# A change to a kernel

A Trainium2 kernel in raw Bass. Each change is traced through the code before it is run; then its result is given, and at the end why.

## The inputs

From the reference program:

~~~python
kernel_name = 'mk_conv_attn_hybrid_d2_conv_nchw128_1196d4'
~~~

The reference program's inputs, by name, type and shape:

~~~text
x: float32 [4, 128, 64, 64]
L0_conv_w_reduce: float32 [32, 128]
L0_conv_b_reduce: float32 [32]
L0_conv_w_span: float32 [392, 32]
L0_conv_b_span: float32 [392]
L1_attn_w_qkv: float32 [384, 128]
L1_attn_w_proj: float32 [128, 128]
L1_attn_b_proj: float32 [128]
L1_ffn_sigma: float32 [16]
L1_ffn_phi: float32 [4096, 16]
L1_ffn_M_u: float32 [4, 3, 128, 128]
L1_ffn_M_phi_plus: float32 [4, 16, 128, 128]
L1_ffn_M_phi_minus: float32 [4, 16, 128, 128]
L1_ffn_log_weights: float32 [4]
L1_ffn_gumbel: float32 [4]
~~~

## The kernel

This version passes the check below. Parts that the changes do not touch are left out, as marked.

~~~python
from contextlib import ExitStack
import concourse.bass as bass
from concourse import mybir
F32 = mybir.dt.float32
F16 = mybir.dt.float16
I32 = mybir.dt.int32
ALU = mybir.AluOpType
ACT = mybir.ActivationFunctionType
AX = mybir.AxisListType
P = 128
B = 4
IMG = 64
T = IMG * IMG
CH = 512
NCH = T // CH
ROWS = CH // IMG
KS = 7
DIL = 2
PAD = 6
GC = 8
CG = P // GC
CR = 32
TAPS = KS * KS
PW = IMG + 2 * PAD
POOL_TAPS = 4
PE_TAPS = KS - POOL_TAPS
PROD_ROWS = 4
KROWS = 3 * CR + 2
RED_SCALE = 256.0
SPAN_SCALE = 4096.0
GN_CH = 4
GN_EPS = 1e-5
LN_EPS = 1e-5
HEADS = 4
HD = P // HEADS
WIN = 64
NW = CH // WIN
NPAIR = NW // 2
NEG = -10000.0
NK = 16
NE = 4
AR = 3
HALF = T // 2
NGRP = HALF // CH
DFT_N = 384
BINS = DFT_N // 2
DB = DFT_N // P
PIECES = HALF // P
SEG = 2 * P
SEGS_N = HALF // SEG
FILT_SCALE = 128.0
U_SCALE = 32.0
MAGIC = 1.5 * 2.0 ** 23
PI = 3.141592653589793
SIN = (-1.0 / 6, 1.0 / 120, -1.0 / 5040, 1.0 / 362880, -1.0 / 39916800)
VK = 3 * NK
PLANE = 16 * VK * 2
F_RI = 2 * PLANE
F_HL = 2 * F_RI
F_BIN = 2 * F_HL
PIECE = 2 * B * P
U_HL = PIECES * PIECE
U_RI = 2 * U_HL
U_BIN = 2 * U_RI
GROUPS = ((4, 4, 16, 4, 0), (2, 2, 8, 8, 1), (1, 1, 4, 16, 2), (0, 1, 2, 16, 3))
def program(nc, x, w_reduce, b_reduce, w_span, b_span, w_qkv, w_proj, b_proj,
# ... lines 67 to 69 left out
    filt = nc.dram_tensor("filt", [BINS, F_BIN], F16, kind="Internal").ap()
    ufreq = nc.dram_tensor("ufreq", [BINS, U_BIN], F16, kind="Internal").ap()
    dft = nc.dram_tensor("dft", [P, DFT_N + DB * SEG], F32, kind="Internal").ap()
    mats = nc.dram_tensor("mats", [NE, P, NK * 2 * P], F32, kind="Internal").ap()
    spill = nc.dram_tensor("spill", [P, B, T], F32, kind="Internal").ap()
    top = ExitStack()
    with top:
        def sb(name, shape, dt=F32, on=top):
            return on.enter_context(nc.sbuf_tensor(name, shape, dt))
        def ps(name, shape, on):
            return on.enter_context(nc.psum_tensor(name, shape, F32))
        def sem(name):
            return top.enter_context(nc.semaphore(name))
# ... lines 83 to 94 left out
        X = sb("X", [P, B, T], on=stX)
        x_in = sem("x_in")
        st0 = ExitStack()
        with st0:
# ... lines 99 to 147 left out
            with nc.Block() as block:
# ... lines 149 to 199 left out
                def _(pe):
# ... lines 201 to 218 left out
                    for n in range(8):
# ... lines 220 to 223 left out
                        for j in range(3):
                            first = j + s
                            last = nc.tensor.matmul(psF[0:BINS // 2, n % 4, 0:8 * VK],
                                                    wave[:, j, wh * BINS + ri:(wh + 1) * BINS:2],
                                                    h_n[:, first:first + 15:2], start=(j == 0), stop=(j == 2))
                        last.then_inc(filt_mm, 1)
                @block.scalar
                def _(act):
# ... lines 232 to 235 left out
                    for n in range(8):
# ... lines 237 to 241 left out
                        nc.scalar.activation(filt_v[:, wh, 0, 1, s, span, 1 - ri], src, ACT.Copy,
                                             scale=-1.0 if ri else 1.0).then_inc(filt_hi, 1)
                    act.wait_ge(v0, 4)
                    nc.scalar.activation(gate_t[:, 2], gate_t[:, 1], ACT.Exp).then_inc(expd, 1)
# ... lines 246 to 250 left out
                def _(dve):
                    made = [0]
                    def chain(ins):
                        made[0] += 1
                        ins.then_inc(h_zero, 1)
                        dve.wait_ge(h_zero, made[0])
                    n = [0]
                    def link(ins):
                        n[0] += 1
                        ins.then_inc(v0, 1)
                        dve.wait_ge(v0, n[0])
# ... lines 262 to 292 left out
                    for n_ in range(8):
# ... lines 294 to 299 left out
                        nc.vector.scalar_tensor_tensor(out=filt_v[:, wh, 1, 1, s, span, 1 - ri], in0=src,
                                                       scalar=-1.0 if ri else 1.0,
                                                       in1=filt_v[:, wh, 0, 1, s, span, 1 - ri], op0=ALU.mult,
                                                       op1=ALU.subtract).then_inc(filt_lo, 1)
# ... lines 304 to 328 left out
        with st1:
# ... lines 330 to 380 left out
            ADDS = KS - 1
            SUMMED = KS * PE_TAPS + POOL_TAPS
            EARLY = PE_TAPS * 5
            LATE = SUMMED - EARLY
            ADD_AT = 2 * PE_TAPS + 8
            with nc.Block() as block:
                @block.sync
                def _(sp):
                    for n in range(3):
                        sp.dma_start(wr_raw[n * CR:(n + 1) * CR], w_reduce).then_inc(cw_in, 16)
                        sp.dma_start(bred[n * CR:(n + 1) * CR, 0:1], b_reduce.rearrange("(c a) -> c a", a=1)).then_inc(cw_in, 16)
                        sp.dma_start(ws_raw[:, :, n], w_span.rearrange("(t r) o -> r t o", r=98)).then_inc(cw_in, 16)
                    sp.dma_start(ws32[3 * CR:KROWS, :], bass.AP(b_span.tensor, 0, [[0, 2], [1, GC * TAPS]])).then_inc(cw_in, 16)
                @block.gpsimd
                def _(pool):
# ... lines 396 to 406 left out
                    for b in range(B):
                        with pool.Fori(0, NCH, 1) as c:
                            g = b * NCH + c
                            for i in range(1, KS):
                                pool.wait_ge(mul, KS + (g * KS + i) * KS + POOL_TAPS)
                                if i == 1:
                                    pool.wait_ge(summed, (g + 1) * SUMMED)
                                else:
                                    pool.wait_ge(pool_added, (g + 1) * ADDS + i - 1)
                                nc.gpsimd.tensor_tensor(sums[:], prod[:, 0] if i == 1 else sums[:], prod[:, i % PROD_ROWS],
                                                        ALU.add).then_inc(pool_added, 1)
                @block.tensor
                def _(pe):
# ... lines 420 to 438 left out
                    def sum_up(g, m):
                        if m < KS * PE_TAPS:
                            i, j = m // PE_TAPS, m % PE_TAPS
                            operand = direct[:, i, j]
                            pe.wait_ge(mul, KS + (g * KS + i) * KS + POOL_TAPS + j + 1)
                        else:
                            operand = sums[:, m - KS * PE_TAPS]
                            pe.wait_ge(pool_added, ADDS + (g + 1) * ADDS)
                        if m == 0:
                            pe.wait_ge(x_added, g + 1)
                        nc.tensor.matmul(psI[:], ident[:], operand.rearrange("p r w -> p (r w)"), start=(m == 0),
                                         stop=(m == SUMMED - 1), skip_group_check=True).then_inc(summed, 1)
                    def chunk(b, c, after_another):
                        g = b * NCH + c
                        for t in range(TAPS):
                            pe.wait_ge(mul, g * TAPS + t + 1)
                            nc.tensor.matmul(taps_ps[:, t % KS], tapw[:, t], red[:, bass.ts(c, CH)],
                                             start=True, stop=True, skip_group_check=True).then_inc(kern, 1)
                            n = t // 2 if t % 2 else (SUMMED - 1 if t == TAPS - 1 else None)
                            if n is None:
                                continue
# ... lines 460 to 496 left out
                def _(dve):
# ... lines 498 to 500 left out
                    def link(ins):
                        n[0] += 1
                        ins.then_inc(v1, 1)
                        dve.wait_ge(v1, n[0])
# ... lines 505 to 558 left out
                    def add_involution(g, b, c):
                        dve.wait_ge(summed, (g + 2) * SUMMED)
                        xv = X[:, b, bass.ts(c, CH)]
                        nc.vector.scalar_tensor_tensor(out=xv, in0=psI[:], scalar=span_m[:, 2:3], in1=xv, op0=ALU.mult,
                                                       op1=ALU.add).then_inc(x_added, 1)
                    def chunk(b, c, before):
                        g = b * NCH + c
                        for i in range(KS):
                            if i != 3:
                                dve.wait_ge(pool_added, g * ADDS + i + PROD_ROWS if i < 3 else
                                            (g + 1) * ADDS + max(i - PROD_ROWS, 1))
                            for j in range(KS):
                                t = i * KS + j
                                if t == ADD_AT and before:
                                    add_involution(*before)
                                if j == POOL_TAPS:
                                    dve.wait_ge(summed, g * SUMMED + (i + 1) * PE_TAPS)
                                dve.wait_ge(kern, g * TAPS + t + 1)
                                dst = prod[:, i % PROD_ROWS, j] if j < POOL_TAPS else direct[:, i, j - POOL_TAPS]
                                at = (c * ROWS + i * DIL) * PW + j * DIL
                                shifted = bass.AP(xpad, at, [[PW * PW, P], [PW, ROWS], [1, IMG]])
                                nc.vector.tensor_tensor(dst, taps_ps[:, j].rearrange("p (r w) -> p r w", w=IMG), shifted,
                                                        ALU.mult).then_inc(mul, 1)
                    for b in range(B):
# ... lines 583 to 588 left out
                        dve.wait_ge(xpad_ready, b + 1)
                        chunk(b, 0, (b * NCH - 1, b - 1, NCH - 1) if b else None)
                        with dve.Fori(1, NCH, 1) as c:
                            chunk(b, c, (b * NCH + c - 1, b, c - 1))
                    add_involution(B * NCH - 1, B - 1, NCH - 1)
        SHARED = B * T
        shared = sb("shared", [P, SHARED], on=stX)
        stN = ExitStack()
        XN = sb("XN", [P, B, 2 + T], on=stN)
# ... lines 598 to 600 left out
        def layer_norm(name, matrices):
            st = ExitStack()
            with st:
# ... lines 604 to 618 left out
                with nc.Block() as block:
                    if matrices:
                        @block.sync
                        def _(sp):
                            def load(k):
                                for sign, m in enumerate((m_plus, m_minus)):
                                    sp.dma_start(m_raw[:, k % 2, sign], bass.AP(m.tensor, k * (P * P), [[P, P], [NK * P * P, NE], [1, P]])).then_inc(raw_in[k % 2], 16)
                            load(0)
                            load(1)
                            for k in range(NK):
                                if k >= 2:
                                    sp.wait_ge(raw_used, 2 * (k - 1))
                                    load(k)
                                if k >= 1:
                                    sp.wait_ge(mt_step, k * (2 * NE - 1))
# ... lines 634 to 639 left out
                    def _(pool):
# ... lines 641 to 649 left out
                        if matrices:
                            for k in range(NK):
# ... lines 652 to 655 left out
                                for q in range(2):
                                    nc.gpsimd.tensor_tensor(mt[:, s, :, q], m_raw[:, s, 0], m_raw[:, s, 1],
                                                            ALU.subtract if q else ALU.add).then_inc(raw_used, 1)
                                pool.wait_ge(raw_used, 2 * (k + 1))
                                for e in range(NE):
# ... lines 661 to 667 left out
                    def _(pe):
# ... lines 669 to 671 left out
                        with pe.Fori(0, B, 1) as b:
                            def mean(c):
                                if c >= 3:
                                    pe.wait_ge(centred, 1 + b * NCH + c - 2)
                                else:
                                    pe.wait_ge(centred, 1 + b * NCH)
                                nc.tensor.matmul(psM[:, c % 3], averager[:], X[:, b, c * CH:(c + 1) * CH],
                                                 start=True, stop=True).then_inc(mean_ready, 1)
                            def var(c):
                                pe.wait_ge(squared, b * NCH + c + 1)
                                if c == 0:
                                    pe.wait_ge(rooted, 1 + b)
                                nc.tensor.matmul(psV[:], mean_col[:, c], sq[:, c % 2], start=(c == 0),
                                                 stop=(c == NCH - 1)).then_inc(summed, 1)
# ... lines 686 to 692 left out
                            for c in range(NCH):
                                if c >= 3:
                                    pe.wait_ge(normed, 1 + b * NCH + c - 2)
                                else:
                                    pe.wait_ge(normed, 1 + b * NCH)
                                nc.tensor.matmul(psS[:, c % 3], spread[:, c], rstd, start=True,
                                                 stop=True).then_inc(spread_out, 1)
                    @block.scalar
                    def _(act):
                        act.sem_inc(rooted, 1)
                        with act.Fori(0, B, 1) as b:
                            for c in range(NCH):
                                act.wait_ge(centred, 1 + b * NCH + c + 1)
                                act.wait_ge(summed, 1 + b * NCH + max(c - 1, 0))
                                nc.scalar.activation(sq[:, c % 2], XN[:, b, 2 + c * CH:2 + (c + 1) * CH],
                                                     ACT.Square).then_inc(squared, 1)
                            act.wait_ge(summed, 1 + b * NCH + NCH)
                            act.wait_ge(inverted, 1 + b)
                            nc.scalar.activation(var_sb, psV[:], ACT.Sqrt, bias=eps_col[0:NCH]).then_inc(rooted, 1)
# ... lines 712 to 733 left out
        with st2:
            used = [0]
            def carve(*dims):
                size = 1
                for d in dims:
                    size *= d
                a = used[0]
                used[0] += size
                assert used[0] <= SHARED
                names = "abcdef"[:len(dims)]
                spec = f"p ({' '.join(names)}) -> p {' '.join(names)}"
                return shared[:, a:a + size].rearrange(spec, **dict(zip(names, dims)))
# ... lines 746 to 781 left out
            ALL = B * NCH
            with nc.Block() as block:
# ... lines 784 to 795 left out
                    def windows(c, s, b, at):
                        pool.wait_ge(v_mm, c + 1)
                        src = XN[:, b, bass.ds(2 + at * CH, CH)].rearrange("p (n a t) -> p n a t", a=1, t=WIN)
                        nc.gpsimd.tensor_copy(xs[:, s], src.to_broadcast([P, NW, 2, WIN])).then_inc(chunk_in, 1)
                    def mask_off(c, s):
                        pool.wait_ge(s_out, 2 + c + 1)
                        sc = pr[:, s].rearrange("p n h k -> p (n h) k")
                        nc.gpsimd.tensor_tensor(sc, sc, neg_mask.to_broadcast([P, NPAIR * HEADS, WIN]),
                                                ALU.add).then_inc(masked, 1)
                    def step(b, i, after_another):
                        c = (b * NCH // 2 + i) * 2
                        windows(c, 0, b, i * 2)
                        if after_another:
                            mask_off(c - 1, 1)
                        windows(c + 1, 1, b, i * 2 + 1)
                        mask_off(c, 0)
# ... lines 812 to 817 left out
                def _(pe):
                    pe.sem_inc(v_mm, 2)
                    def queries_keys(c, s):
                        pe.wait_ge(chunk_in, c + 1)
                        pe.wait_ge(y_out, c + 1)
                        pe.wait_ge(o_out, c + 1)
                        nc.tensor.matmul(psO[:, 0], wqkvT[:, 0], xs[:, s, :, 0], start=True, stop=True)
                        nc.tensor.matmul(psO[:, 1], wqkvT[:, 1], xs[:, s, :, 0], start=True, stop=True).then_inc(qk_mm, 1)
# ... lines 826 to 838 left out
                    def values(c, s):
                        pe.wait_ge(pt_out, 2 + c)
                        for w in range(NW):
                            both = xs[:, s, w].rearrange("p a t -> p (a t)")
                            last = nc.tensor.matmul(psV[:, w // 4, (w % 4) * P:(w % 4 + 1) * P], both,
                                                    wqkvT[:, 2], start=True, stop=True)
                        last.then_inc(v_mm, 1)
# ... lines 846 to 863 left out
                    def project(c, s, queried):
                        pe.wait_ge(o_out, 2 + c + 1)
                        pe.wait_ge(q_out, queried)
                        nc.tensor.matmul(psO[:, 0], wprojT[:], at[:, s], start=True, stop=True).then_inc(y_mm, 1)
                    def step(c, after_another, before_another):
# ... lines 869 to 878 left out
                        if before_another:
                            queries_keys(c + 2, 0)
                        project(c, 0, c + 3 if before_another else c + 2)
                    queries_keys(0, 0)
                    step(0, False, True)
# ... lines 884 to 893 left out
                    def queries_out(c, s):
                        act.wait_ge(qk_mm, c + 1)
                        nc.scalar.activation(qs[:, s], psO[:, 0], ACT.Copy, scale=HD ** -0.5).then_inc(q_out, 1)
                    def values_out(c, s):
                        act.wait_ge(v_mm, 2 + c + 1)
                        for j in range(2):
                            half = slice(j * WIN, (j + 1) * WIN)
                            dst = vs[half, s].rearrange("p w (a j c) -> p (w a) j c", a=2, j=2)[:, :, j]
                            src = psV[half].rearrange("p b (w a j c) -> p (b w a) j c", a=2, j=2, c=HD)[:, :, j]
                            last = nc.scalar.activation(dst, src, ACT.Copy)
                        last.then_inc(v_out, 1)
                    def exponentials(c, s):
                        act.wait_ge(shifted_, c + 1)
                        nc.scalar.activation(pr[:, s], pr[:, s], ACT.Exp).then_inc(exped, 1)
                    def heads_out(c, s):
                        act.wait_ge(pt_mm, c + 1)
                        nc.scalar.activation(pT[:, s].rearrange("p a n q -> p a (n q)"), psV[:], ACT.Copy).then_inc(pt_out, 1)
                        act.wait_ge(o_mm, c + 1)
                        nc.scalar.activation(at[:, s], psO[:, 1], ACT.Copy).then_inc(o_out, 1)
                    def step(c, after_another, before_another):
                        if after_another:
                            exponentials(c - 1, 1)
                            heads_out(c - 1, 1)
                        values_out(c, 0)
                        queries_out(c + 1, 1)
                        exponentials(c, 0)
                        heads_out(c, 0)
                        values_out(c + 1, 1)
                        if before_another:
                            queries_out(c + 2, 0)
# ... lines 924 to 931 left out
                def _(dve):
                    dve.sem_inc(y_out, 3)
                    dve.sem_inc(s_out, 2)
                    dve.wait_ge(mask_fill, 6)
                    rows = [pr[:, s].rearrange("p n h k -> p (n h) k") for s in range(2)]
                    def spread_row(v):
                        return v.rearrange("p (m a) -> p m a", a=1).to_broadcast([P, HEADS * NPAIR, WIN])
                    def keys_out(c, s):
                        dve.wait_ge(qk_mm, c + 1)
                        nc.vector.tensor_copy(ks[:, s], psO[:, 1]).then_inc(k_out, 1)
                    def mask(c, s):
                        dve.wait_ge(s_mm, c + 1)
                        src = psS[:, :, s * NPAIR * WIN:(s + 1) * NPAIR * WIN].rearrange("p h (n k) -> p h n k", k=WIN)
                        keep = keep_mask.rearrange("p (a b) k -> p a b k", a=1).to_broadcast([P, HEADS, NPAIR, WIN])
                        nc.vector.tensor_tensor(pr[:, s].rearrange("p n h k -> p h n k"), src, keep,
                                                ALU.mult).then_inc(s_out, 1)
                    def find_maxima(c, s):
                        dve.wait_ge(masked, c + 1)
                        nc.vector.tensor_reduce(red1[:, s, 0], rows[s], AX.X, ALU.max).then_inc(maxed, 1)
                    def shift(c, s):
                        dve.wait_ge(maxed, c + 1)
                        nc.vector.tensor_tensor(rows[s], rows[s], spread_row(red1[:, s, 0]),
                                                ALU.subtract).then_inc(shifted_, 1)
                    def normalise(c, s):
                        dve.wait_ge(exped, c + 1)
                        nc.vector.tensor_reduce(red1[:, s, 1], rows[s], AX.X, ALU.add).then_inc(sumd, 1)
                        dve.wait_ge(sumd, c + 1)
                        nc.vector.reciprocal(red1[:, s, 2], red1[:, s, 1]).then_inc(recd, 1)
                        dve.wait_ge(recd, c + 1)
                        nc.vector.tensor_tensor(rows[s], rows[s], spread_row(red1[:, s, 2]),
                                                ALU.mult).then_inc(probs, 1)
                    def add_projection(c, b, at_chunk):
                        dve.wait_ge(y_mm, c + 1)
                        xv = X[:, b, bass.ts(at_chunk, CH)]
                        nc.vector.scalar_tensor_tensor(out=xv, in0=psO[:, 0], scalar=bproj[:], in1=xv,
                                                       op0=ALU.add, op1=ALU.add).then_inc(y_out, 1)
# ... lines 968 to 983 left out
                    for b in range(B):
                        step(b, 0, (b - 1, NCH - 2) if b else None)
                        with dve.Fori(1, NCH // 2, 1) as i:
                            step(b, i, (b, i * 2 - 2))
                    add_projection(ALL - 2, B - 1, NCH - 2)
                    normalise(ALL - 1, 1)
                    add_projection(ALL - 1, B - 1, NCH - 1)
        layer_norm("ln2", False)
        SEGS = []
        for A in range(NGRP):
            cuts = sorted({0, CH} | {HALF // 2 ** e - A * CH for e in range(NE) if 0 < HALF // 2 ** e - A * CH < CH})
            SEGS.append([(c0, c1, sum(HALF // 2 ** e > A * CH + c0 for e in range(NE))) for c0, c1 in zip(cuts, cuts[1:])])
        st3 = ExitStack()
        with st3:
            RING = 4
            mu = sb("mu", [P, NE, AR, P], on=st3)
            fwd = shared[:, 8 * PIECE:8 * PIECE + DFT_N]
            uT = shared[:, 0:2 * PIECE].rearrange("p (s z) -> p s z", s=2)
            ut = shared[:, 2 * PIECE:(2 + RING) * PIECE].bitcast(F16).rearrange("p (s h z) -> p s h z", s=RING, h=2)
            psA = ps("psA3", [P, 2, CH], st3)
            psU = ps("psU3", [P, 2 * B, P], st3)
            psF = ps("psF3", [P, 2, 2, CH], st3)
            mu_in = sem("mu_in")
            fwd_in = sem("fwd_in")
            mu_ready = sem("mu_ready")
            ar_mm = sem("ar_mm")
            ar_out = sem("ar_out")
            spilled = sem("spilled")
            ut_mm = sem("ut_mm")
            ut_out = sem("ut_out")
            f_mm = sem("f_mm")
            f_hi = sem("f_hi")
            f_lo = sem("f_lo")
            f_stored = [sem(f"f_stored{n}") for n in range(RING)]
            AG = 2 * NGRP
            STEPS = DB * PIECES
            with nc.Block() as block:
                @block.sync
                def _(sp):
                    sp.dma_start(mu[:], m_u.rearrange("i a d e -> d i a e")).then_inc(mu_in, 16)
                    sp.dma_start(fwd[:], dft[:, 0:DFT_N]).then_inc(fwd_in, 16)
                    sp.wait_ge(mu_in, 16)
                    sp.wait_ge(fwd_in, 16)
                    for b in range(B):
                        sp.wait_ge(ar_out, (b + 1) * AG)
                        sp.dma_start(spill[:, b], X[:, b]).then_inc(spilled, 16)
                    for f in range(STEPS):
                        p, d = f // DB, f % DB
                        at = d * (P // 2) * U_BIN + (1 - p % 2) * (U_HL // 2) + (PIECES // 2 - 1 - p // 2) * PIECE
                        sp.wait_ge(f_hi, f + 1)
                        sp.wait_ge(f_lo, f + 1)
                        sp.dma_start(bass.AP(ufreq.tensor, at, [[U_RI, P], [U_HL, 2], [1, PIECE]]), ut[:, f % RING]).then_inc(f_stored[f % RING], 16)
                    for n in range(RING):
                        sp.wait_ge(f_stored[n], 16 * STEPS // RING)
                    sp.wait_ge(spilled, 16 * B)
                @block.tensor
                def _(pe):
                    pe.wait_ge(mu_ready, NE)
                    for b in range(B):
                        for t in range(AG):
                            par, A = t // NGRP, t % NGRP
                            if b * AG + t >= 2:
                                pe.wait_ge(ar_out, b * AG + t - 1)
                            for si, (c0, c1, ne) in enumerate(SEGS[A]):
                                for a in range(AR):
                                    lo = 2 + 2 * (A * CH + c0) + par - a
                                    last = nc.tensor.matmul(psA[:, t % 2, c0:c1], mu[:, ne - 1, a],
                                                            XN[:, b, lo:lo + 2 * (c1 - c0) - 1:2],
                                                            start=(a == 0), stop=(a == AR - 1))
                            last.then_inc(ar_mm, 1)
                    def pieces(p):
                        if p:
                            pe.wait_ge(ut_out, p)
                        for z in range(2 * B):
                            lo = 2 + z // B + SEG * p
                            last = nc.tensor.transpose(psU[:, z], XN[:, z % B, lo:lo + SEG - 1:2], ident[:])
                        last.then_inc(ut_mm, 1)
                    def transform(p):
                        pe.wait_ge(ut_out, p + 1)
                        for d in range(DB):
                            f = DB * p + d
                            if f >= 2:
                                pe.wait_ge(f_hi, f - 1)
                                pe.wait_ge(f_lo, f - 1)
                            for half in range(2):
                                last = nc.tensor.matmul(psF[:, f % 2, half], fwd[:, d * P:(d + 1) * P],
                                                        uT[:, p % 2, half * CH:(half + 1) * CH], start=True, stop=True)
                            last.then_inc(f_mm, 1)
                    pe.wait_ge(fwd_in, 16)
                    pieces(0)
                    for p in range(PIECES):
                        if p + 1 < PIECES:
                            pieces(p + 1)
                        transform(p)
                @block.scalar
                def _(act):
                    def scale(p):
                        act.wait_ge(ut_mm, p + 1)
                        if p >= 2:
                            act.wait_ge(f_mm, DB * (p - 1))
                        nc.scalar.activation(uT[:, p % 2], psU[:].rearrange("p z c -> p (z c)"), ACT.Copy,
                                             scale=U_SCALE).then_inc(ut_out, 1)
                    scale(0)
                    for p in range(PIECES):
                        if p + 1 < PIECES:
                            scale(p + 1)
                        for d in range(DB):
                            f = DB * p + d
                            act.wait_ge(f_mm, f + 1)
                            if f >= RING:
                                act.wait_ge(f_stored[f % RING], 16 * (f // RING))
                            nc.scalar.activation(ut[:, f % RING, 0], psF[:, f % 2].rearrange("p a c -> p (a c)"),
                                                 ACT.Copy).then_inc(f_hi, 1)
                @block.vector
                def _(dve):
                    dve.wait_ge(mu_in, 16)
                    nc.vector.tensor_scalar(mu[:, 0], mu[:, 0], gate[:, 0:1], None, ALU.mult).then_inc(mu_ready, 1)
                    for e in range(1, NE):
                        dve.wait_ge(mu_ready, e)
                        nc.vector.scalar_tensor_tensor(out=mu[:, e], in0=mu[:, e], scalar=gate[:, e:e + 1],
                                                       in1=mu[:, e - 1], op0=ALU.mult, op1=ALU.add).then_inc(mu_ready, 1)
                    for b in range(B):
                        for t in range(AG):
                            par, A = t // NGRP, t % NGRP
                            dve.wait_ge(ar_mm, b * AG + t + 1)
                            lo = 2 * A * CH + par
                            xv = X[:, b, lo:lo + 2 * CH - 1:2]
                            nc.vector.tensor_tensor(xv, psA[:, t % 2], xv, ALU.add).then_inc(ar_out, 1)
                    for f in range(STEPS):
                        dve.wait_ge(f_hi, f + 1)
                        nc.vector.tensor_tensor(ut[:, f % RING, 1], psF[:, f % 2].rearrange("p a c -> p (a c)"),
                                                ut[:, f % RING, 0], ALU.subtract).then_inc(f_lo, 1)
        stN.close()
        stX.close()
        st4 = ExitStack()
        with st4:
            COLS = 2 * 2 * B * 16
            YH = NK * COLS
            Y = sb("Y", [P, 2, 2, NK, COLS], on=st4)
            area = sb("area", [P, 20480], on=st4)
            area16 = area[:].bitcast(F16)
            F = sb("F", [P, 2, 16 * VK * 2], F16, on=st4)
            M = sb("M", [P, 2 * NK, P], on=st4)
            inv = sb("inv4", [P, DB, SEG], on=st4)
            zT = sb("zT", [P, 2, DFT_N], on=st4)
            xo = sb("xo", [P, 4, 2 * SEG], on=st4)
            psC = ps("psC", [P, 2, 2 * CH], st4)
            psZ = ps("psZ", [P, 2, CH], st4)
            psT = ps("psT4", [P, 2, CH], st4)
            inv_in = sem("inv_in")
            m_in = [sem(f"m_in{n}") for n in range(4)]
            u_in = [sem("u_in0"), sem("u_in1")]
            c_mm = sem("c_mm")
            y_out = [sem("y_act"), sem("y_dve")]
            m_used = sem("m_used")
            z_out = sem("z_out")
            t_mm = sem("t_mm")
            t_out = sem("t_out")
            o_mm = sem("o_mm4")
            o_added = sem("o_added")
            xo_in = [sem(f"xo_in{n}") for n in range(4)]
            stored = [sem(f"stored{n}") for n in range(4)]
            UNITS = 8
            PARTS = 8
            class Group:
                def __init__(self, n, chunk, item, loads):
                    self.n = n
                    self.seg0, self.segs, self.pieces, self.bins, self.set = GROUPS[n]
                    self.chunks = BINS // self.bins
                    self.chunk = chunk
                    self.items = 2 * B * self.segs
                    self.item = item
                    self.loads = loads
                    self.rows = 6 * self.pieces
                    wide = self.bins == 16
                    self.slot = 16 * PIECE if wide else 8 * PIECE
                    self.z_at = 16384 if wide else 20480 - self.items * DFT_N
                    self.n_u = 6 if self.pieces in (16, 2) else 12
                    self.n_f = 6 if self.pieces == 2 else 12
                    self.per_load = 16 * (self.n_u + self.n_f)
                def z(self):
                    return area[:, self.z_at:self.z_at + self.items * DFT_N].rearrange("p (x w) -> p x w", w=DFT_N)
            groups = []
            chunk = item = 0
            loads = 0
            for n in range(len(GROUPS)):
                g = Group(n, chunk, item, loads)
                groups.append(g)
                chunk += g.chunks
                item += g.items
                loads += g.chunks // 2 * g.per_load
            CHUNKS, ITEMS = chunk, item
            with nc.Block() as block:
                @block.sync
                def _(sp):
                    def load(g, i, s, first=False):
                        if first and g.n == 2:
                            sp.wait_ge(c_mm, UNITS * g.chunk)
                        elif not (first and g.n == 0):
                            sp.wait_ge(c_mm, UNITS * (g.chunk + i - 1))
                        half = g.pieces // 2
                        from_piece = (PIECES // 2 - half) * PIECE
                        U = area16[:, s * g.slot:s * g.slot + g.bins * PIECE].rearrange("p (w z) -> p w z", z=PIECE)
                        run = g.segs * VK * 2
                        Fs = F[:, s].rearrange("p (w z) -> p w z", z=run)
                        for copy, (u_part, f_part) in enumerate(((0, 0), (0, 1), (1, 0))):
                            for ri in range(2):
                                row = (2 * copy + ri) * g.pieces
                                at = i * (g.bins * U_BIN) + (ri * U_RI + u_part * U_HL + from_piece)
                                if g.n_u == 6:
                                    step = PIECE if half > 1 else U_HL // 2
                                    sp.dma_start(U[row:row + g.pieces], bass.AP(ufreq.tensor, at, [[step, g.pieces], [U_BIN, g.bins], [1, PIECE]])).then_inc(u_in[s], 16)
                                else:
                                    for par in range(2):
                                        sp.dma_start(U[row + par * half:row + (par + 1) * half], bass.AP(ufreq.tensor, at + par * (U_HL // 2), [[PIECE, half], [U_BIN, g.bins], [1, PIECE]])).then_inc(u_in[s], 16)
                                at = i * (g.bins * F_BIN) + (f_part * F_HL + ri * F_RI + (g.seg0 - half + 8) * (VK * 2))
                                if g.n_f == 6:
                                    sp.dma_start(Fs[row:row + 2], bass.AP(filt.tensor, at, [[PLANE + VK * 2, 2], [F_BIN, g.bins], [1, run]])).then_inc(u_in[s], 16)
                                else:
                                    for par in range(2):
                                        sp.dma_start(Fs[row + par * half:row + (par + 1) * half], bass.AP(filt.tensor, at + par * (PLANE + VK * 2), [[VK * 2, half], [F_BIN, g.bins], [1, run]])).then_inc(u_in[s], 16)
                    def load_x(t, g):
                        j = t - g.item // 2
                        b, seg = j // g.segs, g.seg0 + j % g.segs
                        if t >= 4:
                            sp.wait_ge(stored[t % 4], 16 * (t // 4))
                        sp.dma_start(xo[:, t % 4], spill[:, b, seg * 2 * SEG:(seg + 1) * 2 * SEG]).then_inc(xo_in[t % 4], 16)
                    sp.dma_start(inv[:].rearrange("p d r -> p (d r)"), dft[:, DFT_N:]).then_inc(inv_in, 16)
                    sp.wait_ge(inv_in, 16)
                    load(groups[0], 0, 0, True)
                    load(groups[0], 1, 1, True)
                    for g in groups:
                        with sp.Fori(1, g.chunks // 2, 1) as i:
                            load(g, 2 * i, 0)
                            load(g, 2 * i + 1, 1)
                        if g.n < 3:
                            load(groups[g.n + 1], 0, 0, True)
                        if g.n != 1 and g.n < 3:
                            load(groups[g.n + 1], 1, 1)
                        for t in range(g.item // 2, (g.item + g.items) // 2):
                            load_x(t, g)
                        if g.n == 1:
                            sp.wait_ge(t_mm, g.item + g.items)
                            load(groups[2], 1, 1)
                @block.gpsimd
                def _(pool):
                    def load_matrices(g):
                        for c in range(4):
                            if g.n:
                                pool.wait_ge(m_used, 8 + 4 * (g.chunk - 1) + c + 1)
                            cut = slice(c * NK // 2, (c + 1) * NK // 2)
                            pool.dma_start(M[:, cut].rearrange("p m c -> p (m c)"), mats[g.set, :, c * (NK // 2 * P):(c + 1) * (NK // 2 * P)]).then_inc(m_in[c], 16)
                    load_matrices(groups[0])
                    for g in groups:
                        if g.n < 3:
                            load_matrices(groups[g.n + 1])
                        for t in range(g.item // 2, (g.item + g.items) // 2):
                            j = t - g.item // 2
                            b, seg = j // g.segs, g.seg0 + j % g.segs
                            pool.wait_ge(o_added, 2 * (t + 1))
                            pool.dma_start(out_v[:, b, seg * 2 * SEG:(seg + 1) * 2 * SEG], xo[:, t % 4]).then_inc(stored[t % 4], 16)
                    for n in range(4):
                        pool.wait_ge(stored[n], 16 * (ITEMS // 8))
                @block.tensor
                def _(pe):
                    pe.sem_inc(m_used, 8)
                    def conv(g, j, s, u):
                        c = g.chunk + 2 * j + s
                        par, wg = u % 2, u // 2
                        if u == 0:
                            pe.wait_ge(u_in[s], g.loads + (j + 1) * g.per_load)
                        pe.wait_ge(y_out[par], 1 + 4 * c + wg)
                        U = area16[0:g.rows, s * g.slot:s * g.slot + g.bins * PIECE].rearrange("p (w q b c) -> p w q b c", q=2, b=B, c=P)
                        Fs = F[0:g.rows, s].rearrange("p (w f v z) -> p w v f z", w=g.bins, f=g.segs, v=3)
                        n = 2 * g.segs * 2 * NK
                        for wl in range(g.bins // 4):
                            w = wg * (g.bins // 4) + wl
                            for b in range(B):
                                at = (wl * B + b) * n
                                last = nc.tensor.matmul(psC[:, par, at:at + n], U[:, w, par, b], Fs[:, w, 1 - par:3 - par],
                                                        start=True, stop=True, skip_group_check=True)
                        last.then_inc(c_mm, 1)
                    def mixdown(g, j, s, part):
                        c = g.chunk + 2 * j + s
                        if part == 0:
                            for par in range(2):
                                pe.wait_ge(y_out[par], 1 + 4 * c + 4)
                            pe.wait_ge(z_out, c + 1)
                            if g.n:
                                pe.wait_ge(o_added, g.item)
                        if part % 2 == 0:
                            pe.wait_ge(m_in[part // 2], 16 * (g.n + 1))
                        G2 = 2 * g.segs
                        for kq in range(4 * part, 4 * part + 4):
                            k, q = kq // 2, kq % 2
                            at = s * 2 * YH + k * COLS
                            first, across = (at, YH + G2) if q == 0 else (at + YH, G2 - YH)
                            last = nc.tensor.matmul(psZ[:, s, 0:COLS], M[:, kq],
                                                    bass.AP(Y, first, [[4 * YH, P], [across, 2], [2 * G2, B * g.bins], [1, G2]]),
                                                    start=(kq == 0), stop=(kq == 2 * NK - 1), skip_group_check=True)
                        if part % 2:
                            last.then_inc(m_used, 1)
                    def transposes(g, x):
                        if x == 0:
                            pe.wait_ge(z_out, 2 + g.chunk + g.chunks)
                        y = g.item + x
                        if y >= 2:
                            pe.wait_ge(t_out, y - 1)
                        for d in range(DB):
                            last = nc.tensor.transpose(psT[:, y % 2, d * P:(d + 1) * P], g.z()[:, x % 2 * (g.items // 2) + x // 2, d * P:(d + 1) * P], ident[:])
                        last.then_inc(t_mm, 1)
                    def inverse(g, x):
                        y = g.item + x
                        pe.wait_ge(t_out, y + 1)
                        if y >= 2:
                            pe.wait_ge(o_added, y - 1)
                        for d in range(DB):
                            last = nc.tensor.matmul(psZ[:, y % 2, 0:SEG], zT[:, y % 2, d * P:(d + 1) * P], inv[:, d],
                                                    start=(d == 0), stop=(d == DB - 1), skip_group_check=True)
                        last.then_inc(o_mm, 1)
                    pe.wait_ge(inv_in, 16)
                    for g in groups:
                        for u in range(UNITS):
                            conv(g, 0, 0, u)
                        for u in range(UNITS):
                            conv(g, 0, 1, u)
                            if u:
                                mixdown(g, 0, 0, u - 1)
                        with pe.Fori(1, g.chunks // 2, 1) as j:
                            for s in range(2):
                                for u in range(UNITS):
                                    conv(g, j, s, u)
                                    if u:
                                        mixdown(g, j - 1 + s, 1 - s, u - 1)
                                    else:
                                        mixdown(g, j - 1, s, PARTS - 1)
                        mixdown(g, g.chunks // 2 - 1, 0, PARTS - 1)
                        for part in range(PARTS):
                            mixdown(g, g.chunks // 2 - 1, 1, part)
                        transposes(g, 0)
                        for x in range(g.items):
                            if x + 1 < g.items:
                                transposes(g, x + 1)
                            inverse(g, x)
                def filtered(s, par, wg):
                    per = COLS // 4
                    src = psC[:, par].rearrange("p (x k r) -> p k x r", k=NK, r=2)
                    return Y[:, s, par, :, wg * per:(wg + 1) * per].rearrange("p k (x r) -> p k x r", r=2), src
                @block.scalar
                def _(act):
                    act.sem_inc(y_out[0], 1)
                    act.sem_inc(z_out, 2)
                    def filtered_out(g, j, s, wg):
                        c = g.chunk + 2 * j + s
                        act.wait_ge(c_mm, UNITS * c + 2 * wg + 1)
                        if wg == 0:
                            act.wait_ge(m_used, 4 * c + 4)
                        dst, src = filtered(s, 0, wg)
                        nc.scalar.activation(dst, src, ACT.Copy).then_inc(y_out[0], 1)
                    def mixed_out(g, j, s):
                        c = g.chunk + 2 * j + s
                        act.wait_ge(m_used, 8 + 4 * c + 4)
                        n = B * g.segs
                        src = psZ[:, s, 0:COLS].rearrange("p (o w x r) -> p o w x r", o=2, w=g.bins, r=2)
                        for po in range(2):
                            at = g.z_at + po * n * DFT_N + (2 * j + s) * (2 * g.bins)
                            last = nc.scalar.activation(bass.AP(area, at, [[20480, P], [2, g.bins], [DFT_N, n], [1, 2]]),
                                                        src[:, po], ACT.Copy)
                        last.then_inc(z_out, 1)
                    def transposed_out(y):
                        act.wait_ge(t_mm, y + 1)
                        if y >= 2:
                            act.wait_ge(o_mm, y - 1)
                        nc.scalar.activation(zT[:, y % 2], psT[:, y % 2, 0:DFT_N], ACT.Copy).then_inc(t_out, 1)
                    for g in groups:
                        for s in range(2):
                            for wg in range(4):
                                filtered_out(g, 0, s, wg)
                        with act.Fori(1, g.chunks // 2, 1) as j:
                            for s in range(2):
                                filtered_out(g, j, s, 0)
                                mixed_out(g, j - 1, s)
                                for wg in range(1, 4):
                                    filtered_out(g, j, s, wg)
                        for s in range(2):
                            mixed_out(g, g.chunks // 2 - 1, s)
                        for x in range(g.items):
                            transposed_out(g.item + x)
                @block.vector
                def _(dve):
                    dve.sem_inc(y_out[1], 1)
                    def filtered_out(g, j, s, wg):
                        c = g.chunk + 2 * j + s
                        dve.wait_ge(c_mm, UNITS * c + 2 * wg + 2)
                        if wg == 0:
                            dve.wait_ge(m_used, 4 * c + 4)
                        dst, src = filtered(s, 1, wg)
                        nc.vector.tensor_copy(dst, src).then_inc(y_out[1], 1)
                    for g in groups:
                        for s in range(2):
                            for wg in range(4):
                                filtered_out(g, 0, s, wg)
                        with dve.Fori(1, g.chunks // 2, 1) as j:
                            for s in range(2):
                                for wg in range(4):
                                    filtered_out(g, j, s, wg)
                        for x in range(g.items):
                            y = g.item + x
                            t, po = y // 2, y % 2
                            dve.wait_ge(o_mm, y + 1)
                            dve.wait_ge(xo_in[t % 4], 16 * (t // 4 + 1))
                            v = xo[:, t % 4, po::2]
                            nc.vector.tensor_tensor(v, psZ[:, y % 2, 0:SEG], v, ALU.add).then_inc(o_added, 1)
_INS = ['x', 'L0_conv_w_reduce', 'L0_conv_b_reduce', 'L0_conv_w_span', 'L0_conv_b_span', 'L1_attn_w_qkv',
        'L1_attn_w_proj', 'L1_attn_b_proj', 'L1_ffn_sigma', 'L1_ffn_phi', 'L1_ffn_M_u', 'L1_ffn_M_phi_plus',
        'L1_ffn_M_phi_minus', 'L1_ffn_log_weights', 'L1_ffn_gumbel']
def kernel(**inputs):
    import numpy as np
    import concourse.bacc as bacc
    from concourse.bass_utils import run_bass_kernel_spmd
    nc = bacc.Bacc("TRN2", target_bir_lowering=False, num_devices=1)
    arrays, args = {}, []
    for name in _INS:
        a = np.ascontiguousarray(inputs[name])
        arrays[f"in_{name}"] = a
        args.append(nc.dram_tensor(f"in_{name}", a.shape, mybir.dt.from_np(a.dtype), kind="ExternalInput").ap())
    out = nc.dram_tensor("out_x", inputs["x"].shape, F32, kind="ExternalOutput").ap()
    program(nc, *args, out)
    r = run_bass_kernel_spmd(nc, [arrays], core_ids=[0])
    return r.results[0]["out_x"]
~~~

## The check

Each version is built for the chip and then run in the instruction-level simulator with its race detector on. The run must end, and the outputs must be finite and agree with the reference within bounds. A version can fail by a data race, a semaphore race, a deadlock, NaN or inf, wrong values, a read of memory that it has not written, or a refusal by the build. The simulator fills memory that was never written with NaN and refuses most reads of bytes that still belong to an earlier tile.

## Change 1, to the kernel above

~~~diff
--- before.py
+++ after.py
@@ -1142,6 +1142,7 @@
             o_mm = sem("o_mm4")
             o_added = sem("o_added")
             xo_in = [sem(f"xo_in{n}") for n in range(4)]
+            cleared = sem("cleared")
             stored = [sem(f"stored{n}") for n in range(4)]
             UNITS = 8
             PARTS = 8
@@ -1154,7 +1155,7 @@
                     self.items = 2 * B * self.segs
                     self.item = item
                     self.loads = loads
-                    self.rows = 6 * self.pieces
+                    self.rows = P if n == 1 else 6 * self.pieces
                     wide = self.bins == 16
                     self.slot = 16 * PIECE if wide else 8 * PIECE
                     self.z_at = 16384 if wide else 20480 - self.items * DFT_N
@@ -1181,6 +1182,8 @@
                             sp.wait_ge(c_mm, UNITS * g.chunk)
                         elif not (first and g.n == 0):
                             sp.wait_ge(c_mm, UNITS * (g.chunk + i - 1))
+                        if first and g.n == 1:
+                            sp.wait_ge(cleared, 2 + s)
                         half = g.pieces // 2
                         from_piece = (PIECES // 2 - half) * PIECE
                         U = area16[:, s * g.slot:s * g.slot + g.bins * PIECE].rearrange("p (w z) -> p w z", z=PIECE)
@@ -1219,7 +1222,7 @@
                         if g.n < 3:
                             load(groups[g.n + 1], 0, 0, True)
                         if g.n != 1 and g.n < 3:
-                            load(groups[g.n + 1], 1, 1)
+                            load(groups[g.n + 1], 1, 1, g.n == 0)
                         for t in range(g.item // 2, (g.item + g.items) // 2):
                             load_x(t, g)
                         if g.n == 1:
@@ -1234,6 +1237,12 @@
                             cut = slice(c * NK // 2, (c + 1) * NK // 2)
                             pool.dma_start(M[:, cut].rearrange("p m c -> p (m c)"), mats[g.set, :, c * (NK // 2 * P):(c + 1) * (NK // 2 * P)]).then_inc(m_in[c], 16)
                     load_matrices(groups[0])
+                    nc.gpsimd.memset(area[96:P, 0:8192], 0.0).then_inc(cleared, 1)
+                    pool.wait_ge(cleared, 1)
+                    for s in range(2):
+                        pool.wait_ge(c_mm, UNITS * (groups[0].chunks - 1 + s))
+                        nc.gpsimd.memset(F[:, s], 0.0).then_inc(cleared, 1)
+                        pool.wait_ge(cleared, 2 + s)
                     for g in groups:
                         if g.n < 3:
                             load_matrices(groups[g.n + 1])
@@ -1253,6 +1262,8 @@
                         if u == 0:
                             pe.wait_ge(u_in[s], g.loads + (j + 1) * g.per_load)
                         pe.wait_ge(y_out[par], 1 + 4 * c + wg)
+                        if g.n == 1:
+                            pe.wait_ge(cleared, 3)
                         U = area16[0:g.rows, s * g.slot:s * g.slot + g.bins * PIECE].rearrange("p (w q b c) -> p w q b c", q=2, b=B, c=P)
                         Fs = F[0:g.rows, s].rearrange("p (w f v z) -> p w v f z", w=g.bins, f=g.segs, v=3)
                         n = 2 * g.segs * 2 * NK
~~~

### Trace

1. The hunks in order.
- A new semaphore `cleared`.
- `self.rows` becomes 128 for group 1 and stays `6 * self.pieces` for the others.
- SP's `load` waits for `cleared` at 2+s on a first load into group 1.
- The second first-load of group 1 now passes `first=True`.
- The Pool queue gains a memset of `area[96:P, 0:8192]` and two memsets of `F[:, s]`, each counted on `cleared`.
- `conv` waits for `cleared` at 3 in group 1. Its operands `U` and `Fs` there grow to 128 partitions.

2. Group constants. GROUPS gives pieces 16, 8, 4, 2 and bins 4, 8, 16, 16. BINS is 192, so chunks are 48, 24, 12, 12. Original rows are 96, 48, 24, 12. PIECE is 2*4*128 = 1024 fp16 elements. For groups 0 and 1, `self.slot` is 8192 fp16, or 4096 fp32 words of `area`. Slot 0 is words 0..4095 and slot 1 is words 4096..8191.

3. Do the `cleared` counts hold? Pool increments to 1, waits 1, waits `c_mm` at 8*47 = 376, clears `F[:, 0]`, waits 2, waits `c_mm` at 384, clears `F[:, 1]`, waits 3. Each increment is waited for by its own issuer before the next one starts, so values 1, 2, 3 each have one meaning. SP waits 2 for s=0 and 3 for s=1, and PE waits 3. No ambiguous wait is found.

4. Does the F memset race with group 0 reading F? Chunk 46 (s=0) completes its eighth conv unit at `c_mm` = 376, and chunk 47 (s=1) at 384. Each memset follows the last read of its slot. SP's writes for group 1 come after `sp.wait_ge(cleared, 2 + s)`. The DMA writes that filled F for chunks 46 and 47 were awaited by PE through `u_in[s]` before those convs. Ordered.

5. Does `first=True` on the i=1 load change the other wait? For group 1, `first and g.n == 2` is false and `not (first and g.n == 0)` is true, so the wait is `c_mm` at 8*(48+1-1) = 384, as before. With the enclosing `g` equal to group 2, `g.n == 0` is False, so group 3's second load is as it was. Group 2's second load is untouched.

6. Can Pool's new waits block the kernel? They stand before `load_matrices(groups[1])` and before any store. `c_mm` = 384 needs only group 0's convs. Those are interleaved with mixdowns of earlier chunks, which need group 0's M (already issued), ACT and DVE. SP's first loads of group 0 do not wait on `cleared`. Group 0's `load_x` needs no store for t < 4, and its later trips wait for stores that Pool issues after passing its memsets. SP reaches `load_x` after the group 1 loads, which need `cleared` at 3, and that needs only `c_mm` at 384. No cycle.

7. Legality. `area[96:P]` starts at partition 96, spans 32 partitions, and is SBUF fp32; `F[:, s]` is SBUF fp16. Pool memsets SBUF, and both starts are element aligned. K=128 on the matmul is the full array. The area memset touches partitions 96..127 only, where group 0's DMAs (rows 0..95) do not write, and z (words from 20480-32*384 = 8192) begins where it ends. No race.

8. Are the new F rows defined? F per slot has 16*48*2 = 1536 fp16. Group 1's view is w=8 times run 2*48*2 = 192, also 1536. The memset covers all 128 partitions. Later group 1 loads write only rows 0..47 (copy 0..2, ri 0..1, 8 rows each, largest row 40+8). Rows 48..127 of F stay zero through all 24 chunks. Their products vanish only if the U entries are finite.

9. Who writes the new U rows 48..127 of group 1? Its view is `area16[0:128, s*8192 : s*8192 + 8*1024]`, the whole slot, and `conv` uses every w from 0 to 7. Rows 96..127 are zeroed for words 0..8191, which covers both slots. Rows 48..95 are not in the memset; they would have to come from group 0.

10. Does group 0 fill those rows? Its `U` is `area16[:, s*g.slot : s*g.slot + g.bins*PIECE]` with bins 4, so 4096 fp16 per slot. It writes rows 0..95, fp16 0..4095 for s=0 and 8192..12287 for s=1. Group 1 reads fp16 4096..8191 and 12288..16383 as w = 4..7. Rows 48..95 there are written by neither group's loads nor by the memset. In words these are 2048..4095 and 6144..8191. z begins at 8192 in group 0, so ACT does not write them. Nothing in this stage writes these bytes under `area`.

11. What do they hold at the first read? `conv(g, 0, 0, 4)` with wg=2, w=4 is the first to touch them in slot 0. If `area` counts as fresh, the contents are the NaN fill. If they are leftovers of the closed `X`, `shared` or `XN`, they depend on placement. With stack order X, shared, XN, Y (65536 bytes) covers X and `area` begins where `shared` did. Then words 2048..4095 hold `ut`, finite fp16, but words 6144..8191 lie between `ut` (ending at word 6144) and `fwd` (starting at 8192). Those hold older attention data.

12. Is that older data harmless as fp16? The `carve` layout is left out, so its content is not settled. `carve` hands out views of the fp32 `shared`. If arbitrary fp32 values lie there, the low half of each word is mantissa bits, and about one in 32 has the fp16 exponent all ones, which is inf or NaN. A slot has 2048 such words per row over 48 rows. Only special contents such as constants would escape.

13. Does a zero in F save it? A matmul sums over all K rows, and 0 times inf or NaN is NaN. It reaches `psC`, is copied to `Y`, is mixed into `psZ` and z, and is transposed into group 1's output. No later wait or clear intervenes.

14. Weighing. The synchronisation is sound, and F is fully zeroed. The clear of `area` assumes group 0 filled rows 48..95 across the slot, but group 0 fills only half of each slot. The forecast is NaN in group 1's convolution. A less likely form is a refused stale read, and a small chance remains that the leftovers are all finite.

Verdict before the run: it produces NaN or inf (chance of passing: 12 in 100).

### Result

The version read memory that it had not written, or went out of bounds.

~~~text
RuntimeError: Attempt to read data for sbuf tensor area (id: 56) accessed memory that's potentially conflicting with
  - shared (line 78, 
~~~

## Trying a fix

Step 10 found it: the refused read of `area` (id 56) fits group 1's w = 4..7, rows 48..95, still owned by `shared` (line 78, where the message is cut). The repair must write words 2048..4095 and 6144..8191 there, beside group 0's live loads.

~~~diff
--- before.py
+++ after.py
@@ -1184,5 +1184,5 @@
                             sp.wait_ge(c_mm, UNITS * (g.chunk + i - 1))
                         if first and g.n == 1:
-                            sp.wait_ge(cleared, 2 + s)
+                            sp.wait_ge(cleared, 4 + s)
                         half = g.pieces // 2
                         from_piece = (PIECES // 2 - half) * PIECE
@@ -1238,10 +1238,11 @@
                             pool.dma_start(M[:, cut].rearrange("p m c -> p (m c)"), mats[g.set, :, c * (NK // 2 * P):(c + 1) * (NK // 2 * P)]).then_inc(m_in[c], 16)
                     load_matrices(groups[0])
-                    nc.gpsimd.memset(area[96:P, 0:8192], 0.0).then_inc(cleared, 1)
-                    pool.wait_ge(cleared, 1)
+                    for n, part in enumerate((area[96:P, 0:8192], area[0:96, 2048:4096], area[0:96, 6144:8192])):
+                        nc.gpsimd.memset(part, 0.0).then_inc(cleared, 1)
+                        pool.wait_ge(cleared, n + 1)
                     for s in range(2):
                         pool.wait_ge(c_mm, UNITS * (groups[0].chunks - 1 + s))
                         nc.gpsimd.memset(F[:, s], 0.0).then_inc(cleared, 1)
-                        pool.wait_ge(cleared, 2 + s)
+                        pool.wait_ge(cleared, 4 + s)
                     for g in groups:
                         if g.n < 3:
@@ -1264,5 +1265,5 @@
                         pe.wait_ge(y_out[par], 1 + 4 * c + wg)
                         if g.n == 1:
-                            pe.wait_ge(cleared, 3)
+                            pe.wait_ge(cleared, 5)
                         U = area16[0:g.rows, s * g.slot:s * g.slot + g.bins * PIECE].rearrange("p (w q b c) -> p w q b c", q=2, b=B, c=P)
                         Fs = F[0:g.rows, s].rearrange("p (w f v z) -> p w v f z", w=g.bins, f=g.segs, v=3)
~~~

The three clears are disjoint from each other and from group 0's loads and z. With those loads they write every row 48..127 that group 1 reads. The new risk is the count: `cleared` reaches 3 after `area`, then 4 and 5 after the halves of `F`, so all later waits move by two. Pool waits after each increment, so the order holds. A second fault hidden behind the refused read is the main doubt. Chance of passing: 88 in 100.

The patched version passed the check.

The run confirms that, with the three clears of `area` and the shifted waits on `cleared`, the check passes; the patched version was not run on a chip. It cures the fault, since the missing bytes now get zeros before group 1 reads them, and the wider rows stay. The clears and the counts were tested only together, so no one of those hunks is proven alone.

## Why change 1 failed

The rule is the checker's, stated with the check and seen in the message: most reads of bytes that still belong to an earlier tensor are refused, and a matmul's read of them is, whatever the other operand holds. Before the change, 48 rows kept group 1's read inside what its own loads wrote.

On a chip, zeros in `F` would cancel finite leftovers; an inf or NaN pattern would not vanish. Which bytes lie there is not settled by the printed code: not run.

The trace in hindsight. The place was exact, but the first symptom was ranked wrongly. Steps 9 and 10 decided it; recounted, their rows and words hold.

Step 14 is false in "The forecast is NaN in group 1's convolution. A less likely form is a refused stale read": the refusal came first, as the check's stated rule on earlier tiles' bytes implies.

The result settles step 11's open alternative: the bytes count as leftovers, so the "fresh" NaN fill is not what was met. Step 12 rests on the left-out `carve` views; it was not needed for the refusal. The pass of the patched version shows no second fault behind it.

To carry over. When a change widens what an instruction reads in a reused buffer, list the writers for every row range and every column range under that tensor's name. Zeroing the other operand does not make unwritten bytes readable to this checker.
